# A change to a kernel

A Trainium2 kernel in raw Bass. Each change is traced through the code before it is run; then its result is given, and at the end why.

## The inputs

From the reference program:

~~~python
kernel_name = 'mk_audio_tower_d1_tok_audfeat512_r4_8caf32'
~~~

The reference program's inputs, by name, type and shape:

~~~text
x: float32 [16, 375, 64]
L0_tok_kernel: float32 [9, 64, 128]
L0_tok_bias: float32 [128]
L0_attn_Wq: float32 [128, 128]
L0_attn_bq: float32 [128]
L0_attn_Wk: float32 [128, 128]
L0_attn_bk: float32 [128]
L0_attn_Wo: float32 [128, 128]
L0_attn_bo: float32 [128]
L0_attn_gamma: float32 [128]
L0_attn_beta: float32 [128]
L0_ffn_Wq: float32 [512, 128]
L0_ffn_bq: float32 [512]
L0_ffn_ln_g: float32 [64]
L0_ffn_ln_b: float32 [64]
L0_ffn_keys0: float32 [64, 32]
L0_ffn_keys1: float32 [64, 32]
L0_ffn_expert_down: float32 [4096, 128]
L0_ffn_expert_up: float32 [4096, 128]
~~~

## The kernel

This version passes the check below. Parts that the changes do not touch are left out, as marked.

~~~python
import numpy as np
import concourse.bass as bass
from concourse import mybir
from concourse.alu_op_type import AluOpType as ALU
from contextlib import ExitStack
B, L, C = 16, 375, 64
TAPS, D = 9, 128
T = L - TAPS + 1
NT = 124
OFF = [0, 122, T - NT]
FIRST = [0, 2, OFF[1] + NT - OFF[2]]
KEYS = [OFF[1], OFF[2] - OFF[1], NT]
RADII = [24 // 2, 168 // 2, 180 // 2]
XT = L // 3
H, QD, HALF, PK, TOP = 8, 64, 32, 64, 16
CELLS = [(a, c) for a in range(TOP) for c in range(TOP) if (a + 1) * (c + 1) <= TOP]
NC = len(CELLS)
PAIRS = H // 2
# ... lines 19 to 26 left out
SCORE_SCALE = 1.0 / float(np.sqrt(np.float32(D)))
# ... lines 28 to 52 left out
def build(nc, x, tok_kernel, tok_bias, wq, bq, wk, bk, wo, bo, gamma, beta, fwq, fbq, lng, lnb,
# ... lines 54 to 58 left out
    with ctx:
        def sb(name, shape, dt=f32):
            return ctx.enter_context(nc.sbuf_tensor(name, shape, dt))
        def sem(name):
            return ctx.enter_context(nc.semaphore(name))
        def col(v):
            return v.rearrange("(p a) -> p a", a=1)
# ... lines 66 to 70 left out
        id16 = sb("id16", [128, 128], f16)
# ... lines 72 to 80 stand in the diff
        power = sb("power", [128, 2, 16])
# ... lines 82 to 85 left out
        vecs = sb("vecs", [128, 4 * D + 2 * QD])
        tokb, bob, gam, bet = (vecs[0:NT, i * D:(i + 1) * D] for i in range(4))
# ... lines 88 to 96 stand in the diff
        wgk = sb("wgk", [D, PAIRS, 4 * PK])
        bias_row = sb("bias_row", [1, H * QD])
        bias96 = sb("bias96", [96, 3 * H * QD], bf16)
        bias9T = sb("bias9T", [128, PAIRS, H + 1])
# ... lines 101 to 149 left out
        hn = sb("hn", [NT, 3, D])
# ... lines 151 to 160 stand in the diff
        scores = [sb(f"scores{p}", [NT, H, 2, PK]) for p in range(2)]
# ... lines 162 to 191 left out
        bias9, bias9k = bias_parts3[0][:, 0:H * QD], bias_parts3[0][:, H * QD:3 * H * QD]
        banks3 = ctx.enter_context(nc.psum_tensor("banks3", [128, 3 * 512], f32))
        bankA, bankB, bankC = (banks3[:, i * 512:(i + 1) * 512] for i in range(3))
# ... lines 195 to 200 stand in the diff
        ffn = bankM[0:NT, 512:512 + D]
        turn_in, conv_in, attn_in, ffn_in = (sem(f"{n}_in") for n in ("turn", "conv", "attn", "ffn"))
        zeroed = sem("zeroed")
# ... lines 204 to 210 stand in the diff
        x_turned = sem("x_turned")
# ... lines 212 to 250 left out
        q_done = sem("q_done")
# ... lines 252 to 262 stand in the diff
        vals_scaled = sem("vals_scaled")
# ... lines 264 to 288 left out
        def linker(eng, s, per, call):
            count = [0]
            def link(ins, wait=True):
                count[0] += 1
                assert count[0] <= per
                ins.then_inc(s, 1)
                if wait:
                    eng.wait_ge(s, per * call + count[0])
            return link
        def wait(eng, s, value):
            if not isinstance(value, int) or value > 0:
                eng.wait_ge(s, value)
# ... lines 301 to 308 left out
            def tile(self, t):
                return 3 * self.b + t
            def slot(self, t):
                return (self.par + t) % 2
        def do(step, c, *rest):
            if c.exists:
                step(c, *rest)
        def at(c, b):
            return isinstance(c.j, int) and c.b == b
        def at_most(value, top):
            return min(value, top) if isinstance(value, int) else value
        def high(v):
            return v.bitcast(bf16)[..., 1::2]
# ... lines 322 to 338 left out
        attn_loads += [(wq_sb[:, :], wq), (wk_sb[:, :], wk), (bq_sb[:, :], col(bq)), (bk_sb[:, :], col(bk)), (wo_sb[:, :], wo)]
        ffn_loads = [(fwq_in[:, :, :], fwq.rearrange("(k p) d -> p k d", p=128)), (fbq_row, row(fbq)),
# ... lines 341 to 346 stand in the diff
        @block.sync
        def _(sp):
            def load_x(c):
                b = c.b
                wait(sp, x_turned, b - 1)
                x_b, slot = batch(x, b), x_in[c.par]
                sp.dma_start(slot[:, :, 0, :], x_b[0:L, :].rearrange("(t p) c -> p t c", t=3)).then_inc(x_loaded[c.par], 16)
                sp.dma_start(slot[:, 0:2, 1, :], x_b[1:1 + 2 * XT, :].rearrange("(t p) c -> p t c", t=2)).then_inc(x_loaded[c.par], 16)
                sp.dma_start(slot[0:XT - 1, 2, 1, :], x_b[1 + 2 * XT:L, :]).then_inc(x_loaded[c.par], 16)
            def store(c, t):
# ... lines 357 to 359 left out
                sp.dma_start(batch(out, b)[OFF[t] + f:OFF[t] + NT, :], o_sb[f:NT, t, :]).then_inc(stored[t], 16)
            def start():
                sp.dma_start(id32[:, :], ident).then_inc(turn_in, 16)
                sp.wait_ge(setup_pool, 1)
                load_x(Batch(0, 0))
                for dst, src in attn_loads:
                    sp.dma_start(dst, src).then_inc(attn_in, 16)
                for dst, src in ffn_loads:
                    sp.dma_start(dst, src).then_inc(ffn_in, 16)
# ... lines 369 to 377 stand in the diff
                for r in range(3):
                    for i in range(3):
                        at = 32 * r + (H + 1) * i
                        sp.dma_start(bias_in[at:at + H + 1, :], bias_parts3[r]).then_inc(bias_sent, 16)
# ... lines 382 to 396 left out
        def _(pool):
# ... lines 398 to 417 left out
            def other_masks():
                pool.wait_ge(masks_ready, 1)
                for t in range(3):
                    for w in range(3):
                        lo, hi = band(t, w)
                        last = g.affine_select(out=masks[t, w][:, :], in_=masks[t, w][:, :], compare_op=ALU.is_ge, fill=NEG,
# ... lines 424 to 430 stand in the diff
                g.memset(std3[:, H:H + 1], 1.0)
                for j in range(SHIFTS):
                    last = g.memset(digit_bias[:, j:j + 1], -(EL - 1) / 2.0 / EL - VALUES * j)
                last.then_inc(setup_pool, 1)
                pool.wait_ge(setup_dve, 2)
                link = linker(pool, setup_key, 2, 0)
                link(g.tensor_scalar(key_n[:, :], key_n[:, :], 1.0e-24, None, ALU.max))
                link(g.tensor_tensor(key_n[:, :], key_n[:, :], power[0:PK, 0, 0:2], ALU.pow))
            def p1_windows(c):
                b = c.b
                link = linker(pool, sq_win_ready, 3, b)
# ... lines 442 to 446 left out
            def p1_norm(c):
                b = c.b
                link = linker(pool, wnorm_ready, 2, b)
# ... lines 450 to 471 left out
            def p1_sbias(c, t):
# ... lines 473 to 476 left out
            def p1_xb(c):
# ... lines 478 to 481 left out
            def p1_h(c):
                b = c.b
                link = linker(pool, h_ready, 3, b)
# ... lines 485 to 488 left out
                link(g.tensor_tensor(h[c.par][:, :, :], h[c.par][:, :, :], h0[:, :, :], ALU.add), wait=False)
            def q_std(c, t):
                n = c.tile(t)
# ... lines 492 to 503 stand in the diff
                wait(pool, vals_scaled, 2 * (n - 1))
                g.tensor_tensor(qscale[c.slot(t)][:, :, :].rearrange("p h s -> p (h s)"), nmx[:, :, :].rearrange("p h s -> p (h s)"),
# ... lines 506 to 537 left out
            def select(c, t):
# ... lines 539 to 542 left out
                g.tensor_tensor(wcell[:, 2, :, :], taken[:, :, :], ce[:, :, :], ALU.mult).then_inc(weights, 1)
                pool.wait_ge(exp_ready, n + 1)
                g.tensor_tensor(wsel[:, :, :], taken[:, :, :], cx[:, :, :], ALU.mult).then_inc(weights, 1)
            def normalise(c, t):
# ... lines 547 to 549 left out
                g.tensor_tensor(wn[:, :, :], wsel[:, :, :], wrec[:, :].unsqueeze(2).to_broadcast([NT, H, NC]), ALU.mult).then_inc(weights, 1)
                pool.wait_ge(whigh_ready, n + 1)
# ... lines 552 to 566 stand in the diff
                do(p1_h, c + 1)
                do(rank_sums, c, 1, 0)
                do(p1_rstd, c + 1, 2)
                do(p1_norm, c + 2)
                do(rank_sums, c, 1, 1)
                do(rank_sums, c, 1, 2)
# ... lines 573 to 590 stand in the diff
        @block.scalar
        def _(act):
# ... lines 593 to 604 left out
            def copy_keys():
                act.wait_ge(setup_pe, 3)
                a.activation(wg_rows[:, :, :].rearrange("p k d -> p (k d)"), bankS[:, 0:PAIRS * D], ACT.Copy).then_inc(setup_act, 1)
                act.wait_ge(setup_pe, 4)
                a.activation(key_bd[:, :], bankQ[:, 0:4 * PK], ACT.Copy).then_inc(setup_act, 1)
                act.wait_ge(setup_pe, 5)
                a.activation(bias9T[:, :, :].rearrange("p k n -> p (k n)"), bankM[:, 0:PAIRS * (H + 1)], ACT.Copy).then_inc(setup_act, 1)
            def copy_products():
                act.wait_ge(setup_pe, 6)
# ... lines 614 to 619 stand in the diff
                act.wait_ge(bias_sent, 160)
                a.activation(bias96[:, :], high(bias_in), ACT.Copy).then_inc(setup_act, 1)
            def p1_xT(c):
# ... lines 623 to 626 left out
                a.activation(xT[:, :], bankA[:, 0:L], ACT.Copy).then_inc(xT_ready, 1)
# ... lines 628 to 694 left out
            def p1_axT(c, t):
# ... lines 696 to 705 left out
            def q_gelu(c, low):
# ... lines 707 to 711 left out
                for q in range(TG):
                    last = a.activation(into[:, :, q], of[:, :, q], ACT.Gelu, scale=own_sb[:, q:q + 1])
# ... lines 714 to 735 stand in the diff
                wait(act, ranked, 16 * (n - 1))
                a.activation(scores[c.slot(t)][:, :, :, :].rearrange("p h s e -> p (h s e)"), bankS[0:NT, :], ACT.Copy)\
                 .then_inc(scores_ready, 1)
            def index_floats(c, t):
# ... lines 740 to 742 left out
                a.activation(idxf[c.slot(t)][:, :, :, :], idx[c.slot(t)][:, :, :, :], ACT.Copy, scale=1.0 / WSCALE).then_inc(idxf_ready, 1)
            def cell_exp(c, t):
# ... lines 745 to 748 left out
            def best_exps(c, t):
# ... lines 750 to 752 left out
            def mark(c, t):
# ... lines 754 to 761 left out
            def cells_T(c, t):
# ... lines 763 to 769 left out
            def merged_weights(c, t):
# ... lines 771 to 775 left out
                for j in range(SHIFTS):
                    last = a.activation(eh[:, j, :, :], merged[:, :, 2 * NT:3 * NT], ACT.Identity, bias=digit_bias[:, j:j + 1], scale=1.0 / EL)
                last.then_inc(high_ready, 1)
# ... lines 779 to 856 stand in the diff
# ... lines 857 to 859 left out
            def turn_weights():
# ... lines 861 to 863 left out
                last.then_inc(setup_pe, 1)
                e.transpose(bankM[:, 0:128], down_in[:, :], id32[:, :]).then_inc(setup_pe, 1)
            def key_products():
# ... lines 867 to 878 left out
                last.then_inc(setup_pe, 1)
                pe.wait_ge(setup_act, 5)
                for k in range(PAIRS):
                    last = e.matmul(bankS[:, k * 4 * PK:(k + 1) * 4 * PK], wg_rows[:, k, :], key_bd[:, :], start=True, stop=True)
                last.then_inc(setup_pe, 1)
# ... lines 884 to 889 stand in the diff
                pe.wait_ge(x_loaded[c.par], 48 * (c.j + 1))
# ... lines 891 to 894 left out
            def p1_conv(c):
# ... lines 896 to 904 left out
            def p1_sum_sq(c):
# ... lines 906 to 962 left out
            def p1_wo(c, t):
# ... lines 964 to 972 left out
# ... lines 973 to 979 stand in the diff
            def q_product(c, t):
# ... lines 981 to 1026 stand in the diff
                    part = bankS[0:NT, k * 512:(k + 1) * 512]
                    e.matmul(part, hnT[c.par][:, t, :], wgk[:, 2 * k:2 * k + 2, :].rearrange("p k n -> p (k n)"), start=True, stop=False)
                    last = e.matmul(part, std96T[:, :], bias96[:, (1 + k) * H * QD:(2 + k) * H * QD], start=False, stop=True)
                last.then_inc(scored, 1)
            def turn_cells(c, t):
# ... lines 1032 to 1035 left out
                for i in range(3 * PAIRS):
                    k, part = i // 3, i % 3
# ... lines 1038 to 1040 left out
            def merge_cells(c, t):
# ... lines 1042 to 1062 left out
            def experts_out(c, t):
                m = c.tile(t)
                pe.wait_ge(prod_ready, m + 1)
                for l in range(EL):
# ... lines 1067 to 1132 stand in the diff
            v = nc.vector
# ... lines 1134 to 1146 left out
            def key_norms():
                dve.wait_ge(ffn_in, FFN_LOADED)
                setup_link(v.tensor_tensor(key_sq[:, :, :], key_in[:, :, :], key_in[:, :, :], ALU.mult))
                setup_link(v.tensor_reduce(out=key_n[:, :], in_=key_sq[:, :, :], axis=X, op=ALU.add))
            def centred_weights():
                dve.wait_ge(setup_act, 2)
                for wt, mean in ((fwqT[:, :], fmean[:, :]), (fbq_row, bmean[:, :])):
                    w3 = wt.rearrange("p (h q) -> p h q", h=H)
                    setup_link(v.tensor_reduce(out=mean, in_=w3, axis=X, op=ALU.add))
                    setup_link(v.tensor_scalar(mean, mean, 1.0 / QD, None, ALU.mult))
                    setup_link(v.tensor_tensor(w3, w3, mean.unsqueeze(2).to_broadcast([w3.shape[0], H, QD]), ALU.subtract))
                dve.wait_ge(setup_act, 3)
                for q in range(TG):
                    last = v.tensor_copy(down_x[:, :, :, q], downT[:, :].rearrange("p (h l) -> p l h", l=EL))
                setup_link(last)
                gain, bias = (vecs[:, 4 * D + i * QD:4 * D + (i + 1) * QD] for i in range(2))
                setup_link(v.tensor_tensor(wgT[:, :].rearrange("p (h q) -> p h q", h=H), fwqT[:, :].rearrange("p (h q) -> p h q", h=H),
                                           gain.unsqueeze(1).to_broadcast([D, H, QD]), ALU.mult))
                setup_link(v.tensor_tensor(bias9[0:H, :].rearrange("p (h q) -> p h q", h=H), id32[0:H, 0:H].unsqueeze(2).to_broadcast([H, H, QD]),
                                           bias[0:H, :].unsqueeze(1).to_broadcast([H, H, QD]), ALU.mult))
                setup_link(v.tensor_tensor(bias_row[:, :].rearrange("p (h q) -> p h q", h=H), fbq_row.rearrange("p (h q) -> p h q", h=H),
# ... lines 1168 to 1181 stand in the diff
                        last = v.tensor_scalar(key_z[:, k, HALF * k:HALF * (k + 1)], key_in[:, s, :], key_n[:, s:s + 1], None, ALU.mult)
# ... lines 1183 to 1189 stand in the diff
            def p1_wsq(c):
# ... lines 1191 to 1194 left out
            def p1_tscale(c):
                b = c.b
                link = linker(dve, tscale_ready, 2, b)
# ... lines 1198 to 1201 left out
            def p1_stats(c, i):
# ... lines 1203 to 1227 left out
            def p1_smax(c, t):
# ... lines 1229 to 1234 left out
                for w in range(3):
                    lo, hi = band(t, w)
                    last = v.tensor_tensor_reduce(out=masked[w][:, 0:hi - lo], in0=bankA[0:NT, lo - lo2:hi - lo2], in1=masks[t, w][:, :],
                                                  scale=1.0, scalar=-3.0e38, op0=ALU.add, op1=ALU.max, accum_out=smax[:, w:w + 1])
                last.then_inc(smax_ready, 1)
            def p1_rden(c, t):
# ... lines 1241 to 1244 left out
            def p1_res(c):
# ... lines 1246 to 1249 left out
                v.tensor_tensor(res[:, :, :].rearrange("p t d -> p (t d)"), bankC[0:NT, D:4 * D],
# ... lines 1251 to 1260 stand in the diff
                base = 16 * n + 8 * half + 2 * step
                if half == 0 and step == 0:
                    dve.wait_ge(scores_ready, n + 1)
                    wait(dve, cells_ready, 3 * (n - 1))
                    wait(dve, idxf_ready, n - 1)
                for q in range(2):
                    heads = [(4 * half + 2 * q + i, s) for i in range(2) for s in range(2)]
                    if step > 0:
                        dve.wait_ge(ranked, base - 1 + q)
                    settled(dve, passed_dve)
                    best8 = slice(0, 8) if step < 2 else slice(8, 16)
                    for hd, s in heads:
                        if step % 2 == 0:
                            last = v.max(out=v_[:, hd, s, best8], in_=src[:, hd, s, :])
                        else:
                            last = v.max_index(out=i_[:, hd, s, best8], in_max=v_[:, hd, s, best8], in_values=src[:, hd, s, :])
                    if step == 1:
                        for hd, s in heads:
                            last = v.match_replace(out=src[:, hd, s, :], in_to_replace=v_[:, hd, s, best8], in_values=src[:, hd, s, :], imm_value=NEG)
                    last.then_inc(ranked, 1)
# ... lines 1281 to 1338 left out
            def sum_exps(c, t):
                n = c.tile(t)
                dve.wait_ge(best_exp_ready, n + 1)
                v.tensor_reduce(out=wsum[:, :], in_=best_exp[:, :, :], axis=X, op=ALU.add).then_inc(chosen, 1)
            def invert_sums(c, t):
                n = c.tile(t)
                wait(dve, weights, 4 * n)
# ... lines 1346 to 1363 stand in the diff
                do(rank, c + -1, 1, 1, 2)
# ... lines 1365 to 1449 stand in the diff
_INS = ["x", "L0_tok_kernel", "L0_tok_bias", "L0_attn_Wq", "L0_attn_bq", "L0_attn_Wk", "L0_attn_bk", "L0_attn_Wo", "L0_attn_bo",
        "L0_attn_gamma", "L0_attn_beta", "L0_ffn_Wq", "L0_ffn_bq", "L0_ffn_ln_g", "L0_ffn_ln_b", "L0_ffn_keys0", "L0_ffn_keys1",
        "L0_ffn_expert_down", "L0_ffn_expert_up"]
def kernel(**inputs):
# ... lines 1454 to 1456 left out
    arrays, args = {}, []
# ... lines 1458 to 1464 stand in the diff
    out = nc.dram_tensor("out_0", (B, T, D), mybir.dt.float32, kind="ExternalOutput").ap()
# ... lines 1466 to 1468 left out
~~~

## The check

Each version is built for the chip and then run in the instruction-level simulator with its race detector on. The run must end, and the outputs must be finite and agree with the reference within bounds. A version can fail by a data race, a semaphore race, a deadlock, NaN or inf, wrong values, a read of memory that it has not written, or a refusal by the build. The simulator fills memory that was never written with NaN and refuses most reads of bytes that still belong to an earlier tile.

## Change 1, to the kernel above

~~~diff
--- before.py
+++ after.py
@@ -72,9 +72,11 @@
         idb = sb("idb", [128, 128], bf16)
         merge_sb = sb("merge_sb", [2 * NC, 2 * SLOTS], f16)
         own_sb = sb("own_sb", [128, TG])
-        blocks_sb = sb("blocks_sb", [128, 6])
+        blocks_sb = sb("blocks_sb", [128, 7])
+        gain_col, bias_col = sb("gain_col", [128, 1]), sb("bias_col", [128, 1])
+        q_sum_w = sb("q_sum_w", [128, 10])
+        q_lin = sb("q_lin", [D, 20])
         ones = sb("ones", [128, 128])
-        ones3 = sb("ones3", [3, NT], bf16)
         third = sb("third", [128, 1])
         eps3, tiny3, minus_scale = sb("eps3", [NT, 3]), sb("tiny3", [NT, 3]), sb("minus_scale", [NT, 3])
         digit_bias = sb("digit_bias", [128, SHIFTS])
@@ -88,9 +90,6 @@
         fbq_row = fbq_in[:, :]
         fwq_in = sb("fwq_in", [128, 4, D])
         fwqT = sb("fwqT", [D, H * QD])
-        fbq3 = sb("fbq3", [3, H * QD], bf16)
-        fbq_part = sb("fbq_part", [1, 2, H * QD], bf16)
-        fbq_rest = sb("fbq_rest", [1, 2, H * QD])
         eps8, guard8 = sb("eps8", [NT, H]), sb("guard8", [NT, H])
         wgT = sb("wgT", [D, H * QD])
         wg_rows = sb("wg_rows", [128, PAIRS, D])
@@ -151,10 +150,13 @@
         hnT = [sb(f"hnT{p}", [D, 3, NT]) for p in range(2)]
         act_g = [sb(f"act_g{p}", [128, 3, NG, EL, TG]) for p in range(2)]
         sqT = sb("sqT", [128, PAIRS * NT])
+        half_sums = sb("half_sums", [NT, PAIRS, 8])
+        nlin = sb("nlin", [NT, H, 2])
         qvar = sb("qvar", [NT, H])
         std3 = sb("std3", [NT, 32])
         std96T = sb("std96T", [96, NT], bf16)
         qguard = sb("qguard", [NT, H])
+        nss = sb("nss", [NT, H, 2])
         nmx = sb("nmx", [NT, H, 2])
         qscale = [sb(f"qscale{p}", [NT, H, 2]) for p in range(2)]
         val_s = sb("val_s", [NT, H, 2, TOP])
@@ -195,6 +197,7 @@
         bankQ = ctx.enter_context(nc.psum_tensor("bankQ", [128, 512], f32))
         bankS = ctx.enter_context(nc.psum_tensor("bankS", [128, 1024], f32))
         bankM = ctx.enter_context(nc.psum_tensor("bankM", [128, 1024], f32))
+        q_sums_ps = bankQ[0:NT, 0:10 * PAIRS].rearrange("p (k c) -> p k c", c=10)
         wcT_ps = bankS[0:2 * NC, :].bitcast(f16).rearrange("p (k n) -> p k n", k=2)
         merged = bankM[:, :].rearrange("p (k n) -> p k n", k=2)
         coef = bankM[:, 0:NG * EL * TG].rearrange("p (g l t) -> p g l t", g=NG, l=EL)
@@ -204,7 +207,6 @@
         masks_ready = sem("masks_ready")
         setup_pool, setup_dve, setup_act, setup_pe = (sem(f"setup_{e}") for e in ("pool", "dve", "act", "pe"))
         passed_dve, passed_pool = sem("passed_dve"), sem("passed_pool")
-        setup_fbq, fbq_spread = sem("setup_fbq"), sem("fbq_spread")
         setup_key = sem("setup_key")
         setup_parts, bias_sent = sem("setup_parts"), sem("bias_sent")
         x_loaded = [sem(f"x_loaded{p}") for p in range(2)]
@@ -252,11 +254,11 @@
         squared = sem("squared")
         qsum_done = sem("qsum_done")
         qvar_ready = sem("qvar_ready")
-        squared2 = sem("squared2")
+        lin_done = sem("lin_done")
+        sums_ready = sem("sums_ready")
         std_ready = sem("std_ready")
         std_turned = sem("std_turned")
         stdT_ready = sem("stdT_ready")
-        q2_done = sem("q2_done")
         nss_ready = sem("nss_ready")
         nmx_ready = sem("nmx_ready")
         qscale_ready = sem("qscale_ready")
@@ -341,6 +343,8 @@
                      (vecs[:, 4 * D:4 * D + QD], every(lng)), (vecs[:, 4 * D + QD:4 * D + 2 * QD], every(lnb)),
                      (key_in[:, 0, :], keys0), (key_in[:, 1, :], keys1), (down_in[:, :], down[0:128, :]),
                      (own_sb[:, :], own), (blocks_sb[:, :], blocks), (merge_sb[:, :], merge)]
+        for i in range(2):
+            ffn_loads += [(gain_col[i * QD:(i + 1) * QD, :], col(lng)), (bias_col[i * QD:(i + 1) * QD, :], col(lnb))]
         for t in range(TG):
             ffn_loads.append((up_x[t:128:TG, :, :], up[0:128, :].rearrange("(h l) o -> h l o", l=EL)))
         ATTN_LOADED, FFN_LOADED = 16 * len(attn_loads), 16 * len(ffn_loads)
@@ -369,9 +373,6 @@
             def spread():
                 sp.wait_ge(setup_dve, 12)
                 sp.dma_start(bias9[H:H + 1, :], bias_row[:, :]).then_inc(bias_sent, 16)
-                sp.wait_ge(setup_fbq, 5)
-                for k in range(2):
-                    sp.dma_start(fbq3[1 + k:2 + k, :], fbq_part[0:1, k, :]).then_inc(fbq_spread, 16)
             def send_parts():
                 sp.wait_ge(setup_parts, 2)
                 sp.wait_ge(zeroed, 2)
@@ -424,7 +425,6 @@
                                                base=OFF[t] - lo + RADII[w], pattern=[[-1, hi - lo]], channel_multiplier=1)
                 last.then_inc(masks_ready, 1)
             def setup_ffn():
-                g.memset(ones3[:, :], 1.0)
                 g.memset(eps8[:, :], 1.0e-5)
                 g.memset(guard8[:, :], 1.0e-24)
                 g.memset(std3[:, H + 1:32], 0.0)
@@ -492,12 +492,24 @@
                 link = linker(pool, std_ready, 4, n)
                 pool.wait_ge(qvar_ready, n + 1)
                 wait(pool, std_turned, n)
+                wait(pool, nss_ready, 2 * n)
                 wait(pool, nmx_ready, n)
                 link(g.tensor_tensor(std3[:, 0:H], qvar[:, :], power[0:NT, 1, 0:H], ALU.pow))
                 for i in range(2):
                     part, rest = std3[:, i * (H + 1):(i + 1) * (H + 1)], std3[:, (i + 1) * (H + 1):(i + 2) * (H + 1)]
                     link(g.tensor_tensor(rest, part, high(part), ALU.subtract), wait=i == 0)
                 link(g.tensor_tensor(qguard[:, :], qvar[:, :], guard8[:, :], ALU.mult), wait=False)
+            def q_nss(c, t):
+                n = c.tile(t)
+                link = linker(pool, nss_ready, 2, n)
+                pool.wait_ge(sums_ready, n + 1)
+                pool.wait_ge(std_ready, 4 * n + 1)
+                wait(pool, nmx_ready, n)
+                by_pair = lambda v: v.rearrange("p (k h) s -> p k h s", h=2)
+                lin, squares = (half_sums[:, :, i:i + 4].rearrange("p k (h s) -> p k h s", s=2) for i in (4, 0))
+                std = std3[:, 0:H].rearrange("p (k h) -> p k h", h=2).unsqueeze(3).to_broadcast([NT, PAIRS, 2, 2])
+                link(g.tensor_tensor(by_pair(nlin[:, :, :]), lin, std, ALU.mult))
+                link(g.tensor_tensor(by_pair(nss[:, :, :]), by_pair(nlin[:, :, :]), squares, ALU.add), wait=False)
             def q_scale(c, t):
                 n = c.tile(t)
                 pool.wait_ge(nmx_ready, n + 1)
@@ -552,15 +564,13 @@
                 pool.wait_ge(weights, 4 * n + 3)
                 g.tensor_tensor(wcell[:, 1, :, :], wn[:, :, :], wcell[:, 0, :, :], ALU.subtract).then_inc(weights, 1)
             def body(c):
-                do(q_std, c, 1)
-                do(p1_xb, c + 1)
-                do(p1_sbias, c + 1, 2)
                 do(rank_sums, c, 0, 0)
                 do(rank_sums, c, 0, 1)
+                do(p1_windows, c + 2)
                 do(rank_sums, c, 0, 2)
+                do(q_nss, c, 1)
                 do(q_scale, c, 1)
                 do(select, c, 0)
-                do(p1_windows, c + 2)
                 do(normalise, c, 0)
                 do(p1_rstd, c + 1, 1)
                 do(q_std, c, 2)
@@ -573,18 +583,23 @@
                 do(p1_h0, c + 2)
                 do(q_std, c + 1, 0)
                 do(p1_rstd, c + 2, 0)
+                do(select, c, 1)
+                do(q_nss, c, 2)
                 do(q_scale, c, 2)
-                do(select, c, 1)
+                if at(c, -2):
+                    other_masks()
+                    setup_ffn()
                 do(normalise, c, 1)
                 do(rank_sums, c, 2, 0)
                 do(rank_sums, c, 2, 1)
+                do(p1_sbias, c + 2, 0)
+                do(q_nss, c + 1, 0)
                 do(q_scale, c + 1, 0)
-                if at(c, -2):
-                    other_masks()
-                    setup_ffn()
+                do(p1_xb, c + 2)
                 do(rank_sums, c, 2, 2)
-                do(p1_sbias, c + 2, 0)
                 do(p1_sbias, c + 2, 1)
+                do(q_std, c + 1, 1)
+                do(p1_sbias, c + 2, 2)
                 do(select, c, 2)
                 do(normalise, c, 2)
             run(pool, start, body, lambda: None)
@@ -614,6 +629,9 @@
                 a.activation(wgk[:, :, :].rearrange("p k n -> p (k n)"), bankS[:, :], ACT.Copy).then_inc(setup_act, 1)
                 act.wait_ge(setup_pe, 7)
                 a.activation(bias9k, bankM[0:H + 1, 0:4 * PAIRS * PK], ACT.Copy).then_inc(setup_act, 1)
+                act.wait_ge(setup_pe, 8)
+                a.activation(q_lin[:, :], bankQ[:, 0:20], ACT.Copy).then_inc(setup_act, 1)
+                a.activation(bias9[:, 0:4 * PAIRS], bankQ[0:H + 1, 20:20 + 4 * PAIRS], ACT.Copy, scale=blocks_sb[0:H + 1, 6:7]).then_inc(setup_act, 1)
                 act.wait_ge(ffn_in, FFN_LOADED)
                 act.wait_ge(setup_pool, 3)
             def copy_parts():
@@ -714,22 +732,25 @@
                 last.then_inc(gelu_done, 1)
             def q_squares(c, t):
                 n = c.tile(t)
-                act.wait_ge(q_done, n + 1)
-                a.activation(sqT[:, :], bankQ[:, 0:PAIRS * NT], ACT.Square, scale=QD ** -0.5).then_inc(squared, 1)
+                for k in range(PAIRS):
+                    act.wait_ge(q_done, PAIRS * n + k + 1)
+                    a.activation(sqT[:, k * NT:(k + 1) * NT], bankQ[:, k * NT:(k + 1) * NT], ACT.Square, bias=q_lin[:, 16 + k:17 + k]).then_inc(squared, 1)
             def q_var(c, t):
                 n = c.tile(t)
                 act.wait_ge(qsum_done, n + 1)
                 wait(act, std_ready, 4 * n)
-                a.activation(qvar[:, :], bankQ[0:NT, 0:H], ACT.Identity, bias=eps8[:, 0:1]).then_inc(qvar_ready, 1)
+                a.activation(qvar[:, :].rearrange("p (k h) -> p k h", h=2), q_sums_ps[:, :, 0:2], ACT.Identity, bias=eps8[:, 0:1]).then_inc(qvar_ready, 1)
             def q_stdT(c, t):
                 n = c.tile(t)
                 act.wait_ge(std_turned, n + 1)
                 wait(act, scored, n)
-                a.activation(std96T[:, :], bankQ[0:96, 0:NT], ACT.Copy).then_inc(stdT_ready, 1)
-            def q_norms(c, t):
-                n = c.tile(t)
-                act.wait_ge(q2_done, n + 1)
-                a.activation(sqT[:, :], bankQ[:, 0:PAIRS * NT], ACT.Square).then_inc(squared2, 1)
+                wait(act, lin_done, n)
+                a.activation(std96T[:, :], bankQ[0:96, NT:2 * NT], ACT.Copy).then_inc(stdT_ready, 1)
+            def q_halves(c, t):
+                n = c.tile(t)
+                act.wait_ge(lin_done, n + 1)
+                wait(act, nss_ready, 2 * n)
+                a.activation(half_sums[:, :, :], q_sums_ps[:, :, 2:10], ACT.Copy).then_inc(sums_ready, 1)
             def q_scores(c, t):
                 n = c.tile(t)
                 act.wait_ge(scored, n + 1)
@@ -779,78 +800,78 @@
                 a.activation(expert[:, :, :], merged[:, :, 2 * NT:3 * NT], ACT.Copy).then_inc(high_ready, 1)
                 a.activation(wm[:, :, :, :].rearrange("p k s n -> p k (s n)"), merged[:, :, 0:2 * NT], ACT.Copy).then_inc(wm_ready, 1)
             def body(c):
-                do(q_squares, c, 1)
+                do(best_exps, c + -1, 2)
+                do(p1_probs, c + 1, 0)
+                do(p1_diag, c + 1, 0)
                 if not at(c, 0):
                     do(q_scores, c, 0)
+                do(cell_exp, c + -1, 2)
+                do(q_squares, c, 1)
+                do(q_var, c, 1)
                 do(mark, c + -1, 2)
-                do(p1_diag, c + 1, 0)
-                do(q_var, c, 1)
-                do(weight_high, c + -1, 2)
                 do(p1_probs, c + 1, 1)
                 do(p1_attnT, c + 1, 0)
+                do(p1_diag, c + 1, 1)
+                do(q_stdT, c, 1)
+                do(p1_xT, c + 2)
+                do(p1_axT, c + 1, 0)
+                do(weight_high, c + -1, 2)
+                do(p1_probs, c + 1, 2)
+                do(p1_attnT, c + 1, 1)
+                do(q_halves, c, 1)
                 do(cells_T, c + -1, 2)
-                do(p1_diag, c + 1, 1)
-                do(p1_axT, c + 1, 0)
-                do(q_stdT, c, 1)
-                do(p1_probs, c + 1, 2)
-                do(q_norms, c, 1)
-                do(p1_attnT, c + 1, 1)
+                do(p1_diag, c + 1, 2)
                 do(index_floats, c, 0)
+                do(p1_axT, c + 1, 1)
                 do(merged_weights, c + -1, 2)
+                do(best_exps, c, 0)
                 do(q_scores, c, 1)
-                do(p1_diag, c + 1, 2)
-                do(best_exps, c, 0)
+                do(mark, c, 0)
                 do(cell_exp, c, 0)
-                do(p1_axT, c + 1, 1)
-                do(mark, c, 0)
                 do(p1_attnT, c + 1, 2)
-                do(p1_xT, c + 2)
-                do(q_squares, c, 2)
                 do(p1_axT, c + 1, 2)
+                do(weight_high, c, 0)
                 if at(c, -1):
                     copy_keys()
-                do(weight_high, c, 0)
+                do(q_squares, c, 2)
                 do(q_var, c, 2)
                 do(p1_ln, c + 1, 1)
+                do(cells_T, c, 0)
                 if at(c, -1):
                     copy_products()
-                do(cells_T, c, 0)
                 do(p1_convT, c + 2)
                 do(q_stdT, c, 2)
                 do(merged_weights, c, 0)
-                do(q_norms, c, 2)
+                do(q_halves, c, 2)
                 do(p1_ln, c + 1, 2)
                 do(q_scores, c, 2)
+                do(index_floats, c, 1)
                 do(p1_hnT, c + 1)
-                do(index_floats, c, 1)
                 do(p1_tanh, c + 2)
                 do(q_squares, c + 1, 0)
                 do(q_var, c + 1, 0)
-                do(mark, c, 1)
                 if at(c, -1):
                     copy_parts()
                 if at(c, -2):
                     copy_weights()
-                do(q_stdT, c + 1, 0)
                 do(cell_exp, c, 1)
                 do(best_exps, c, 1)
+                do(mark, c, 1)
+                do(q_stdT, c + 1, 0)
                 do(p1_ln, c + 2, 0)
-                do(q_norms, c + 1, 0)
-                do(p1_xlT, c + 2)
+                do(q_halves, c + 1, 0)
                 do(weight_high, c, 1)
-                do(q_gelu, c + 1, 0)
-                do(p1_qk, c + 2)
-                do(q_gelu, c + 1, 1)
-                do(cells_T, c, 1)
                 if at(c, -1):
                     q_scores(c + 1, 0)
+                do(q_gelu, c + 1, 0)
+                do(p1_xlT, c + 2)
+                do(cells_T, c, 1)
+                do(q_gelu, c + 1, 1)
+                do(index_floats, c, 2)
+                do(p1_qk, c + 2)
                 do(q_gelu, c + 1, 2)
-                do(index_floats, c, 2)
                 do(merged_weights, c, 1)
                 do(q_gelu, c + 1, 3)
-                do(cell_exp, c, 2)
-                do(p1_probs, c + 2, 0)
-                do(best_exps, c, 2)
             run(act, start, body, lambda: None)
         @block.tensor
         def _(pe):
@@ -884,6 +905,11 @@
                 pe.wait_ge(setup_act, 6)
                 for k in range(PAIRS):
                     last = e.matmul(bankM[0:H + 1, k * 4 * PK:(k + 1) * 4 * PK], bias9T[:, k, :], key_bd[:, :], start=True, stop=True)
+                last.then_inc(setup_pe, 1)
+                for k in range(PAIRS):
+                    e.matmul(bankQ[:, 4 * k:4 * k + 4], wg_rows[:, k, :], q_sum_w[:, 6:10], start=True, stop=True)
+                    e.matmul(bankQ[:, 16 + k:17 + k], fbq_row[:, k * 128:(k + 1) * 128], ones[0:1, 0:1], start=True, stop=True)
+                    last = e.matmul(bankQ[0:H + 1, 20 + 4 * k:24 + 4 * k], bias9T[:, k, :], q_sum_w[:, 6:10], start=True, stop=True)
                 last.then_inc(setup_pe, 1)
             def p1_turn_x(c):
                 b = c.b
@@ -973,7 +999,7 @@
             def q_inner(c, low):
                 b = c.b
                 if low == 0:
-                    pe.wait_ge(nmx_ready, 3 * b + 1)
+                    pe.wait_ge(sums_ready, 3 * b + 1)
                 wait(pe, gelu_done, EL * b + low)
                 e.matmul(bankQ[:, 0:3 * NT], down_x[:, low, :, :].rearrange("p h t -> p (h t)"),
                          hnT[c.par][:, :, :].rearrange("p t n -> p (t n)"), start=True, stop=True).then_inc(inner_done, 1)
@@ -981,46 +1007,37 @@
                 b, n = c.b, c.tile(t)
                 pe.wait_ge(hnT_ready, b + 1)
                 if at(c, 0):
-                    pe.wait_ge(setup_act, 8)
-                    pe.wait_ge(setup_pool, 3)
-                    pe.wait_ge(fbq_spread, 32)
-                wait(pe, nmx_ready, n)
+                    pe.wait_ge(setup_act, 10)
+                wait(pe, sums_ready, n)
                 if t == 1:
                     pe.wait_ge(gelu_done, EL * (b + 1))
                 for k in range(PAIRS):
-                    e.matmul(bankQ[:, k * NT:(k + 1) * NT], fwqT[:, k * 128:(k + 1) * 128], hnT[c.par][:, t, :], start=True, stop=False)
-                    last = e.matmul(bankQ[:, k * NT:(k + 1) * NT], fbq3[:, k * 128:(k + 1) * 128], ones3[:, :], start=False, stop=True)
-                last.then_inc(q_done, 1)
+                    e.matmul(bankQ[:, k * NT:(k + 1) * NT], fwqT[:, k * 128:(k + 1) * 128], hnT[c.par][:, t, :], start=True, stop=True).then_inc(q_done, 1)
             def q_sums(c, t):
                 n = c.tile(t)
-                pe.wait_ge(squared, n + 1)
                 for k in range(PAIRS):
-                    last = e.matmul(bankQ[0:NT, 2 * k:2 * k + 2], sqT[:, k * NT:(k + 1) * NT], blocks_sb[:, 0:2], start=True, stop=True)
+                    pe.wait_ge(squared, PAIRS * n + k + 1)
+                    last = e.matmul(bankQ[0:NT, 10 * k:10 * k + 6], sqT[:, k * NT:(k + 1) * NT], q_sum_w[:, 0:6], start=True, stop=True)
                 last.then_inc(qsum_done, 1)
             def q_turn_std(c, t):
                 n = c.tile(t)
                 pe.wait_ge(std_ready, 4 * n + 3)
                 for r in range(3):
-                    last = e.matmul(bankQ[32 * r:32 * (r + 1), 0:NT], high(std3[:, :]), idb[0:NT, 0:NT], start=True, stop=True)
+                    last = e.matmul(bankQ[32 * r:32 * (r + 1), NT:2 * NT], high(std3[:, :]), idb[0:NT, 0:NT], start=True, stop=True)
                 last.then_inc(std_turned, 1)
-            def q_second(c, t):
+            def q_linear(c, t):
                 n = c.tile(t)
                 pe.wait_ge(stdT_ready, n + 1)
                 if at(c, 0) and t == 0:
-                    pe.wait_ge(setup_act, 9)
-                for k in range(PAIRS):
-                    e.matmul(bankQ[:, k * NT:(k + 1) * NT], wgT[:, k * 128:(k + 1) * 128], hnT[c.par][:, t, :], start=True, stop=False)
-                    last = e.matmul(bankQ[:, k * NT:(k + 1) * NT], bias96[:, k * 128:(k + 1) * 128], std96T[:, :], start=False, stop=True)
-                last.then_inc(q2_done, 1)
-            def q_half_sums(c, t):
-                n = c.tile(t)
-                pe.wait_ge(squared2, n + 1)
-                for k in range(PAIRS):
-                    last = e.matmul(bankQ[0:NT, 4 * k:4 * k + 4], sqT[:, k * NT:(k + 1) * NT], blocks_sb[:, 2:6], start=True, stop=True)
-                last.then_inc(nss_ready, 1)
+                    pe.wait_ge(setup_act, 11)
+                by_pair = lambda v: v.rearrange("p (k c) -> p k c", c=4)
+                e.matmul(q_sums_ps[:, :, 6:10], hnT[c.par][:, t, :], by_pair(q_lin[:, 0:16]), start=True, stop=False)
+                e.matmul(q_sums_ps[:, :, 6:10], std96T[:, :], by_pair(bias96[:, 0:16]), start=False, stop=True).then_inc(lin_done, 1)
             def q_score(c, t):
                 n = c.tile(t)
                 pe.wait_ge(stdT_ready, n + 1)
+                if at(c, 0) and t == 0:
+                    pe.wait_ge(setup_act, 11)
                 wait(pe, scores_ready, n)
                 wait(pe, wcT_ready, n - 1)
                 for k in range(2):
@@ -1067,66 +1084,63 @@
                     last = e.matmul(ffn, prod[:, l, :], up_x[:, l, :], start=l == 0, stop=l == EL - 1)
                 last.then_inc(ffn_done, 1)
             def body(c):
-                do(p1_scores, c, 2)
+                do(q_linear, c + -1, 1)
+                do(p1_wo, c, 0)
                 do(turn_cells, c + -2, 2)
                 do(experts_out, c + -2, 1)
-                do(q_turn_std, c + -1, 1)
-                do(p1_ax, c, 0)
-                do(p1_turn_attn, c, 1)
-                do(q_second, c + -1, 1)
+                do(p1_ax, c, 1)
                 do(merge_cells, c + -2, 2)
                 do(q_score, c + -1, 1)
-                do(q_half_sums, c + -1, 1)
-                do(p1_wo, c, 0)
-                do(p1_ax, c, 1)
                 do(p1_turn_attn, c, 2)
-                do(p1_turn_x, c + 1)
-                do(q_product, c + -1, 2)
                 do(p1_wo, c, 1)
                 do(p1_ax, c, 2)
+                do(p1_wo, c, 2)
                 do(scatter, c + -2, 2)
-                do(p1_wo, c, 2)
+                do(q_product, c + -1, 2)
                 do(q_sums, c + -1, 2)
                 do(experts_out, c + -2, 2)
+                do(turn_cells, c + -1, 0)
                 if at(c, 0):
                     key_products()
+                do(p1_conv, c + 1)
+                do(p1_sum_sq, c + 1)
                 if at(c, -1):
                     turn_weights()
-                do(turn_cells, c + -1, 0)
-                do(p1_conv, c + 1)
+                do(q_turn_std, c + -1, 2)
                 do(merge_cells, c + -1, 0)
-                do(q_turn_std, c + -1, 2)
-                do(p1_sum_sq, c + 1)
-                do(q_second, c + -1, 2)
+                do(q_linear, c + -1, 2)
                 do(q_score, c + -1, 2)
-                do(q_half_sums, c + -1, 2)
+                do(p1_turn_conv, c + 1)
                 do(p1_turn_hn, c)
-                do(p1_turn_conv, c + 1)
                 do(q_product, c, 0)
                 do(q_sums, c, 0)
                 do(scatter, c + -1, 0)
                 do(q_turn_std, c, 0)
-                do(q_second, c, 0)
+                do(q_linear, c, 0)
                 do(experts_out, c + -1, 0)
-                do(q_half_sums, c, 0)
-                do(p1_turn_xl, c + 1)
-                do(q_inner, c, 0)
-                do(p1_project, c + 1)
-                do(q_inner, c, 1)
                 if at(c, 0):
                     q_score(c, 0)
+                do(q_inner, c, 0)
+                do(p1_turn_xl, c + 1)
+                do(turn_cells, c + -1, 1)
+                do(q_inner, c, 1)
+                do(p1_project, c + 1)
+                do(q_inner, c, 2)
+                do(merge_cells, c + -1, 1)
                 do(p1_scores, c + 1, 0)
-                do(turn_cells, c + -1, 1)
-                do(q_inner, c, 2)
-                do(p1_scores, c + 1, 1)
-                do(merge_cells, c + -1, 1)
                 do(q_inner, c, 3)
                 if not at(c, 0):
                     do(q_score, c, 0)
+                do(p1_scores, c + 1, 1)
                 do(q_product, c, 1)
                 do(q_sums, c, 1)
+                do(p1_turn_attn, c + 1, 0)
+                do(p1_scores, c + 1, 2)
                 do(scatter, c + -1, 1)
-                do(p1_turn_attn, c + 1, 0)
+                do(p1_ax, c + 1, 0)
+                do(p1_turn_x, c + 2)
+                do(q_turn_std, c, 1)
+                do(p1_turn_attn, c + 1, 1)
             run(pe, start, body, lambda: None)
         @block.vector
         def _(dve):
@@ -1168,14 +1182,11 @@
                                            gain[0:1, :].unsqueeze(1).to_broadcast([1, H, QD]), ALU.mult))
                 dve.wait_ge(masks_ready, 2)
             def bias_parts():
-                part = linker(dve, setup_fbq, 5, 0)
-                part(v.tensor_copy(fbq3[0:1, :], fbq_row))
-                part(v.tensor_tensor(fbq_rest[:, 0, :], fbq_row, fbq3[0:1, :], ALU.subtract))
-                part(v.tensor_copy(fbq_part[:, 0, :], fbq_rest[:, 0, :]))
-                part(v.tensor_tensor(fbq_rest[:, 1, :], fbq_rest[:, 0, :], fbq_part[:, 0, :], ALU.subtract))
-                part(v.tensor_copy(fbq_part[:, 1, :], fbq_rest[:, 1, :]))
                 dve.wait_ge(setup_key, 2)
                 dve.wait_ge(zeroed, 2)
+                v.tensor_copy(q_sum_w[:, 0:2], blocks_sb[:, 0:2])
+                v.tensor_scalar(q_sum_w[:, 2:6], blocks_sb[:, 2:6], gain_col[:, 0:1], gain_col[:, 0:1], ALU.mult, ALU.mult)
+                v.tensor_scalar(q_sum_w[:, 6:10], blocks_sb[:, 2:6], bias_col[:, 0:1], 2.0, ALU.mult, ALU.mult)
                 for hd in range(2):
                     for s in range(2):
                         k = 2 * hd + s
@@ -1183,7 +1194,7 @@
                 setup_link(last)
             def split_bias():
                 part = linker(dve, setup_parts, 2, 0)
-                dve.wait_ge(setup_act, 8)
+                dve.wait_ge(setup_act, 10)
                 dve.wait_ge(bias_sent, 16)
                 for r in range(2):
                     part(v.tensor_tensor(bias_parts3[r + 1], bias_parts3[r], high(bias_parts3[r]), ALU.subtract))
@@ -1251,10 +1262,10 @@
                                 xb[:, :, :].rearrange("p t d -> p (t d)"), ALU.add).then_inc(res_ready, 1)
             def q_guard(c, t):
                 n = c.tile(t)
-                dve.wait_ge(nss_ready, n + 1)
+                dve.wait_ge(nss_ready, 2 * (n + 1))
                 dve.wait_ge(std_ready, 4 * (n + 1))
                 wait(dve, qscale_ready, n)
-                v.tensor_tensor(nmx[:, :, :], bankQ[0:NT, 0:2 * H].rearrange("p (h s) -> p h s", s=2), qguard[:, :].unsqueeze(2).to_broadcast([NT, H, 2]), ALU.max).then_inc(nmx_ready, 1)
+                v.tensor_tensor(nmx[:, :, :], nss[:, :, :], qguard[:, :].unsqueeze(2).to_broadcast([NT, H, 2]), ALU.max).then_inc(nmx_ready, 1)
             def rank(c, t, half, step):
                 n = c.tile(t)
                 src, v_, i_ = scores[c.slot(t)], val[c.slot(t)], idx[c.slot(t)]
@@ -1346,18 +1357,15 @@
                 dve.wait_ge(chosen, 10 * n + 9)
                 v.reciprocal(wrec[:, :], wsum[:, :]).then_inc(chosen, 1)
             def body(c):
-                if at(c, -1):
-                    key_norms()
-                do(invert_sums, c + -1, 0)
-                do(rank, c + -1, 1, 0, 0)
-                do(rank, c + -1, 1, 0, 1)
+                do(p1_res, c)
+                do(product, c + -2, 2)
+                do(p1_stats, c, 1)
                 do(rank, c + -1, 1, 0, 2)
-                do(product, c + -2, 2)
-                do(p1_res, c)
-                do(p1_stats, c, 1)
                 do(p1_moments, c, 1)
                 do(rank, c + -1, 1, 0, 3)
                 do(rank, c + -1, 1, 1, 0)
+                if at(c, -1):
+                    key_norms()
                 do(p1_shift, c, 1)
                 do(finish, c + -2, 2)
                 do(rank, c + -1, 1, 1, 1)
@@ -1365,85 +1373,88 @@
                 do(rank, c + -1, 1, 1, 3)
                 do(p1_stats, c, 2)
                 do(p1_moments, c, 2)
+                do(one_low, c + -1, 0)
                 if at(c, 0):
                     split_bias()
                 do(one_high, c + -1, 0, 0)
-                do(one_low, c + -1, 0)
                 do(p1_shift, c, 2)
                 do(p1_wsq, c + 1)
                 do(one_high, c + -1, 0, 1)
+                do(q_guard, c + -1, 2)
                 do(low_weights, c + -1, 0)
-                do(q_guard, c + -1, 2)
+                do(p1_tscale, c + 1)
                 do(rank, c + -1, 2, 0, 0)
-                do(p1_tscale, c + 1)
                 do(choose, c + -1, 1, 0)
                 do(choose, c + -1, 1, 1)
                 do(choose, c + -1, 1, 2)
                 do(choose, c + -1, 1, 3)
                 do(p1_stats, c + 1, 0)
+                do(sum_exps, c + -1, 1)
                 do(p1_moments, c + 1, 0)
                 do(rank, c + -1, 2, 0, 1)
                 do(p1_shift, c + 1, 0)
-                if at(c, -1):
-                    centred_weights()
                 do(product, c + -1, 0)
-                do(sum_exps, c + -1, 1)
+                do(invert_sums, c + -1, 1)
                 do(rank, c + -1, 2, 0, 2)
                 do(rank, c + -1, 2, 0, 3)
-                do(finish, c + -1, 0)
-                do(invert_sums, c + -1, 1)
-                do(q_guard, c, 0)
                 do(rank, c + -1, 2, 1, 0)
                 do(rank, c + -1, 2, 1, 1)
                 do(rank, c + -1, 2, 1, 2)
+                do(q_guard, c, 0)
+                do(finish, c + -1, 0)
                 do(rank, c + -1, 2, 1, 3)
-                do(p1_smax, c + 1, 0)
+                if at(c, 0):
+                    for step in range(4):
+                        rank(c, 0, 0, step)
+                if at(c, -1):
+                    centred_weights()
                 do(choose, c + -1, 2, 0)
                 do(choose, c + -1, 2, 1)
                 do(choose, c + -1, 2, 2)
                 do(choose, c + -1, 2, 3)
                 do(one_high, c + -1, 1, 0)
+                do(p1_smax, c + 1, 0)
                 do(one_low, c + -1, 1)
                 do(one_high, c + -1, 1, 1)
+                do(p1_rden, c + 1, 0)
                 do(low_weights, c + -1, 1)
-                if at(c, 0):
-                    for step in range(4):
-                        rank(c, 0, 0, step)
+                do(p1_smax, c + 1, 1)
                 do(sum_exps, c + -1, 2)
-                do(p1_rden, c + 1, 0)
-                do(p1_smax, c + 1, 1)
-                do(invert_sums, c + -1, 2)
                 if not at(c, 0):
                     do(rank, c, 0, 0, 0)
                     do(rank, c, 0, 0, 1)
-                if not at(c, 0):
-                    do(rank, c, 0, 0, 2)
-                do(product, c + -1, 1)
                 do(p1_rden, c + 1, 1)
+                do(invert_sums, c + -1, 2)
                 do(p1_smax, c + 1, 2)
-                if not at(c, 0):
-                    do(rank, c, 0, 0, 3)
                 if at(c, 0):
                     for step in range(4):
                         rank(c, 0, 1, step)
                 if not at(c, 0):
+                    do(rank, c, 0, 0, 2)
+                if not at(c, 0):
+                    do(rank, c, 0, 0, 3)
+                if not at(c, 0):
                     do(rank, c, 0, 1, 0)
                     do(rank, c, 0, 1, 1)
                     do(rank, c, 0, 1, 2)
-                do(finish, c + -1, 1)
-                do(p1_rden, c + 1, 2)
+                do(product, c + -1, 1)
                 if not at(c, 0):
                     do(rank, c, 0, 1, 3)
+                do(p1_rden, c + 1, 2)
                 do(choose, c, 0, 0)
+                do(finish, c + -1, 1)
                 do(choose, c, 0, 1)
                 do(choose, c, 0, 2)
+                do(choose, c, 0, 3)
                 do(one_high, c + -1, 2, 0)
                 do(one_low, c + -1, 2)
                 do(q_guard, c, 1)
                 do(one_high, c + -1, 2, 1)
-                do(choose, c, 0, 3)
+                do(low_weights, c + -1, 2)
                 do(sum_exps, c, 0)
-                do(low_weights, c + -1, 2)
+                do(rank, c, 1, 0, 0)
+                do(rank, c, 1, 0, 1)
+                do(invert_sums, c, 0)
                 if at(c, -1):
                     bias_parts()
             run(dve, start, body, lambda: None)
@@ -1458,7 +1469,9 @@
     given = [(name, np.ascontiguousarray(inputs[name])) for name in _INS]
     given += [("merge", merge_matrix()), ("identity", np.eye(128, dtype=np.float32)),
               ("own", np.tile(np.eye(TG, dtype=np.float32), (EH, 1))),
-              ("blocks", np.concatenate([np.kron(np.eye(k, dtype=np.float32), np.ones((128 // k, 1), np.float32)) for k in (2, 4)], 1))]
+              ("blocks", np.concatenate([np.kron(np.eye(2, dtype=np.float32), np.full((QD, 1), 1.0 / QD, np.float32)),
+                                         np.kron(np.eye(4, dtype=np.float32), np.ones((HALF, 1), np.float32)),
+                                         np.where(np.arange(128) < H, 0.5, 1.0).astype(np.float32)[:, None]], 1))]
     for name, a in given:
         arrays[f"in_{name}"] = a
         args.append(nc.dram_tensor(f"in_{name}", a.shape, mybir.dt.from_np(a.dtype), kind="ExternalInput").ap())
~~~

### Trace

1. Hunks in order.
- SBUF: `blocks_sb` grows to 7 columns. New are `gain_col`, `bias_col`, `q_sum_w`, `q_lin`, `half_sums`, `nlin`, `nss`; `ones3`, `fbq3`, `fbq_part`, `fbq_rest` go.
- PSUM: `q_sums_ps` views `bankQ[0:NT, 0:40]` as four groups of ten columns.
- Semaphores: `lin_done` and `sums_ready` are new; `squared2`, `q2_done`, `setup_fbq`, `fbq_spread` go.
- SP: four more loads on `ffn_in`; the fbq spread goes.
- Pool: new `q_nss`, an extra wait in `q_std`, new order.
- ACT: two more setup copies; `q_squares` runs per pair; `q_stdT` reads columns NT:2NT; `q_halves` replaces `q_norms`; new order.
- PE: a setup step 8; `q_product` and `q_sums` run per pair; `q_linear` replaces `q_second` and `q_half_sums`; new order.
- DVE: `bias_parts` builds `q_sum_w`; `split_bias` waits for 10; `q_guard` reads `nss`; new order.
- Host: `blocks` holds 1/QD, ones, and a 0.5/1 column.

2. Algebra. The old value is the half sum of (g·q + b·std)². Expanded, it is g²q² + std·(2gbq + b²·std). `q_sum_w[:, 2:6]` gives g², and `[:, 6:10]` gives 2b. `wg_rows` times 2b gives the first term of `lin`. `bias9T` times 2b gives 2b² for rows 0 to 7, halved by column 6 of `blocks_sb`, and 2·g·fbq·b for row 8 at scale 1. `nlin = lin*std` and `nss = nlin + squares` match. The variance uses 1/QD blocks and a fbq bias through `q_lin[:, 16+k]`. Values agree.

3. Layout. `q_sums` writes columns 10k to 10k+5: 0..5, 10..15, 20..25, 30..35. `q_linear` writes 6..9, 16..19, 26..29, 36..39. `half_sums` copies 2:10 of each group, so squares sit at 0:4 and linear terms at 4:8, as `q_nss` slices them. `q_turn_std` writes 124..247, clear of column 39.

4. Written bits. Do the starts in `q_turn_std` and `q_linear` destroy the squares? Per the Trainium skill's PSUM page, a starting matmul clears bits of the bank, not data. `q_linear` then opens one group and closes it with its second matmul, with no start between. The squares remain.

5. Setup counts. ACT's old 8th increment was `bias9k`; the new two are 9 and 10, and `bias96` is 11. `split_bias` waits 10, `q_product` 10, `q_linear` 11. ACT's overwrite of `bias9[:, 0:16]` follows `setup_pe` 8, whose matmuls use `bias9T`, made from the old `bias9` before. The remaining bias columns of `bias96` used by `q_score` start at 512. PE step 8 writes bankQ after `setup_act` 5 and 6, so the key copy is finished.

6. Who writes `q_sum_w` before PE reads it? Three DVE instructions before the `key_z` writes, whose last carries `setup_link`. DVE is strict FIFO, and PE step 8 uses `key_bd`, derived from `key_z`. The exact PE wait is in lines left out. `gain_col` is loaded before `key_norms` passes `FFN_LOADED`, computed from the list length.

7. Tile buffers, for n = 0, 1 and 47. `half_sums`: ACT waits `nss_ready` 2n, i.e. 0, 2, 94. `nss`: Pool waits `nmx_ready` n. `std3`: `q_std` waits `nss_ready` 2n, so the broadcast read has ended; the same wait orders `nlin` for the next tile. `std96T`: ACT waits both `scored` n and `lin_done` n. `q_guard` waits `nss_ready` 2(n+1). Each semaphore has one incrementing engine.

8. Bank Q handoffs after the squares: `q_var` before `std_ready`, before `q_turn_std`; `q_stdT` before `q_linear`; `q_halves` before the next `q_product` through `wait(pe, sums_ready, n)`, and before `q_inner` through `3 * b + 1`. All are whole handoffs.

9. Does the per-pair part keep that? Take n = 0. PE issues the matmul of k = 0 to columns 0..123 and increments `q_done` to 1. ACT waits `PAIRS * n + k + 1` = 1 and reads columns 0..123 of bankQ on 128 partitions. PE meanwhile issues k = 1 to columns 124..247 with no wait in the loop. The bytes are disjoint; the bank and all four quadrants are the same.

10. The second half repeats it. `q_sums` waits `squared` 1 and writes bankQ columns 0..5, while ACT, having `q_done` 2, reads columns 124..247. Column 35 is the highest written, so only squared bytes are overwritten, but the bank is again shared. The removed form had `last.then_inc(q_done, 1)` and one Square over all four pairs, which kept PE and ACT apart. The middle tile n = 24 (values 97..100) and the last, n = 47 (189..192), behave alike.

11. Is disjointness enough? The PSUM page says two different engines on one bank and quadrant collide even at different addresses, with a hardware error and wrong reads. Nothing orders ACT's read of pair 0 against PE's write of pair 1, and with back-to-back matmuls an overlap is near certain.

12. Deadlock over the new order. PE: `q_turn_std(c,1)`, `p1_turn_attn(c+1,1)`, then `q_linear(c,1)`. ACT: `q_stdT(c,1)`, `p1_attnT(c+1,1)`, then `q_halves(c,1)`: consistent. Pool places `q_std(c+1,1)` ahead of `select(c,2)`; ACT's `q_var` comes before `mark(c-1,2)`, so no cycle shows. Pool's `q_nss` precedes `q_scale` in each tile, and DVE's `q_guard` sits between. In the setup, `key_norms` still runs ahead of `centred_weights`, and Pool's `setup_ffn` waits only for it. Bodies of several steps are left out.

13. Weighing. Arithmetic, counts and buffer reuse hold. The one violated rule is the bank sharing in `q_product`/`q_squares`/`q_sums`, met at tile 0. It fails if the race check works by bank; if it works by bytes alone, the version would pass. The forecast is a PSUM bank conflict, with considerable doubt.

Verdict before the run: it fails with a data race (chance of passing: 47 in 100).

### Result

The version failed with a data race.

~~~text
PsumBankConflict: PSUM bank conflict (core 0): Activation READ(bankQ) and the earlier PE WRITE(bankQ) both use PSUM bank 3, partitions 0-31, and nothing orders them: the earlier instruction is PE instruction #111 and engine Activation is only synchronized with PE instructions through #108.
Prior Instruction I-5069 :  PE Matmult out=[dt.float32@bankQ_set+372:[[512, 128], [1, 124]]] in=[dt.float32@hnT0_set:[[372, 128], [1, 124]], dt.float32@fwqT_set+384:[[512, 128], [1, 128]]] start_tensor_calc=True stop_tensor_calc=True tile_size=(128, 128) tile_position=(0, 0)  update:S[q_done]++1
Current Instruction I-2661 : ACT Activation wait:S[q_done]>=1 out=[dt.float32@sqT_set:[[496, 128], [1, 124]]] in=[dt.float32@bankQ_set:[[512, 128], [1, 124]], dt.float32@q_lin_set+16:[[20, 128], [1, 1]], 1, 0] func=ActivationFunctionType.Square  update:S[squared]++1
~~~

## Trying a fix

Steps 9 and 11 found it: the message's prior write, `bankQ_set+372` with `fwqT_set+384`, is pair 3 (PE #111), while `q_done`>=1 covers only pair 0 (#108). Step 10's `squared` wait has the same slip. With all eight banks allocated, whole-tile waits are the repair.

~~~diff
--- before.py
+++ after.py
@@ -733,6 +733,6 @@
             def q_squares(c, t):
                 n = c.tile(t)
+                act.wait_ge(q_done, PAIRS * (n + 1))
                 for k in range(PAIRS):
-                    act.wait_ge(q_done, PAIRS * n + k + 1)
                     a.activation(sqT[:, k * NT:(k + 1) * NT], bankQ[:, k * NT:(k + 1) * NT], ACT.Square, bias=q_lin[:, 16 + k:17 + k]).then_inc(squared, 1)
             def q_var(c, t):
@@ -1016,6 +1016,6 @@
             def q_sums(c, t):
                 n = c.tile(t)
+                pe.wait_ge(squared, PAIRS * (n + 1))
                 for k in range(PAIRS):
-                    pe.wait_ge(squared, PAIRS * n + k + 1)
                     last = e.matmul(bankQ[0:NT, 10 * k:10 * k + 6], sqT[:, k * NT:(k + 1) * NT], q_sum_w[:, 0:6], start=True, stop=True)
                 last.then_inc(qsum_done, 1)
~~~

ACT now starts only after all four products, and PE writes sums only after all four squares, so both bank handoffs are whole. The totals are 4 for n = 0 and 192 for n = 47, which match the four increments per tile. Neither loop waits inside, so no new cycle arises. The failure came early, so a later fault in setup, the new order or left-out bodies may still be hidden; a pass remains likelier. Chance of passing: 80 in 100.

The patched version deadlocked.

~~~text
DeadlockException: Deadlock detected!
simulate(): machine quiescent with 9 timeline(s) still parked — deadlock:
  Core 0: PL waits for DVE, DVE waits for PL.
  The program has branches, so an instruction said to be still to come may never run.
  Core 0: PL is stuck at I-419 (EventSemaphore, just before kernel.py:476): smax_ready (Sem145) is 3 and must be >= 4. DVE I-16142 (ISA, kernel.py:1248) would add 1, but comes 57 instructions after I-10279, where DVE is stuck; 20 more instructions would add to it.
  Core 0: DVE is stuck at I-10279 (EventSemaphore, just before kernel.py:1268): nss_ready (Sem172) is 0 and must be >= 2. PL I-423 (TensorTensor, kernel.py:511) would add 1, but comes 3 instructions after I-419, where PL is stuck; 47 more instructions would add to it.
[cut]
~~~

### A second try, on top of the first

The bank conflict is gone; a deadlock that it hid now shows, in a message that is cut. Pool's wait for `smax_ready` 4 is `p1_sbias(c + 2, 0)`, batch 1, which the change set before `q_nss(c + 1, 0)`. DVE holds `q_guard(c, 0)`, waiting for `nss_ready` 2, before `p1_smax(c + 1, 0)`: a cycle. That `p1_sbias` also precedes `rank_sums(c, 2, 2)`. `q_nss(c, 2)` has the same slip: `q_std(c + 1, 0)` waits for the `nss_ready` count it completes, yet runs earlier on Pool; `select(c, 1)` likely needs `choose`, after `q_guard`. The repair moves three Pool calls: `q_nss(c, 2)` before `p1_h0`, likely dependent on the later `p1_tscale`; `q_nss(c + 1, 0)` behind `normalise(c, 1)`; `p1_sbias` behind all `rank_sums`.

~~~diff
--- before.py
+++ after.py
@@ -581,9 +581,9 @@
                 do(rank_sums, c, 1, 1)
                 do(rank_sums, c, 1, 2)
+                do(q_nss, c, 2)
                 do(p1_h0, c + 2)
                 do(q_std, c + 1, 0)
                 do(p1_rstd, c + 2, 0)
                 do(select, c, 1)
-                do(q_nss, c, 2)
                 do(q_scale, c, 2)
                 if at(c, -2):
@@ -591,11 +591,11 @@
                     setup_ffn()
                 do(normalise, c, 1)
+                do(q_nss, c + 1, 0)
                 do(rank_sums, c, 2, 0)
                 do(rank_sums, c, 2, 1)
-                do(p1_sbias, c + 2, 0)
-                do(q_nss, c + 1, 0)
                 do(q_scale, c + 1, 0)
                 do(p1_xb, c + 2)
                 do(rank_sums, c, 2, 2)
+                do(p1_sbias, c + 2, 0)
                 do(p1_sbias, c + 2, 1)
                 do(q_std, c + 1, 1)
~~~

Each `q_nss` now comes before the Pool steps that wait for DVE work behind its `q_guard`, and before the next tile's `q_std`. ACT's `q_halves` precedes `weight_high(c, 1)`, so `q_nss(c + 1, 0)` after `normalise(c, 1)` waits for nothing new. Counts are unchanged. The risk is another cycle through left-out waits, such as those of `p1_xb`, `p1_windows` or `rank_sums`, or a value or race fault not yet reached. A pass is somewhat likelier than not. Chance of passing: 66 in 100.

The patched version passed the check.

The run confirms that no bank conflict or deadlock remains in the simulator; the patched version was not run on a chip. The patch cures both faults. It gives up the overlap of PE and ACT between pairs in `bankQ`; the per-pair increments stay. No run tested the three Pool moves singly, and the exact places rest partly on guesses at left-out lines: `select`'s need of `choose`, and `p1_h0`'s of `p1_tscale`.

## Why change 1 failed

By the Trainium skill's PSUM page, two engines on one bank and quadrant collide even at disjoint columns; a chip would be exposed too. `last.then_inc(q_done, 1)` and one Square kept them apart.

The second rule: on an in-order queue, a wait cannot end if its increment stands behind it, directly or through another engine's wait. Before, PE's `q_half_sums` raised `nss_ready`, so `q_guard` needed no later Pool step.

The trace in hindsight. The forecast of a PSUM bank conflict was right, and steps 9 to 11 decided it. Step 11 names pair 1's write; the message names pair 3's, which the same missing order leaves open. The result settles step 13's doubt: bytes that differ did not save the version.

Step 12's "no cycle shows" is false, and so are step 13's "The one violated rule" and its "if it works by bytes alone, the version would pass": the Pool order would still have deadlocked. The second run deadlocked between Pool and DVE. Printed lines were enough to find one such fault: `q_std(c + 1, 0)` waits for `nss_ready` at 2n, a count that `q_nss(c, 2)`, later on the same queue, has to complete. Step 7 recounts that wait for buffer reuse, but does not set it against the new order.

Step 6 says that PE step 8 uses `key_bd`, which is false: its matmuls read `wg_rows`, `fbq_row`, `ones`, `bias9T` and `q_sum_w`. The order still follows indirectly, because PE issues step 8 after `pe.wait_ge(setup_act, 5)`, which covers the `key_bd` copy; the PE lines that lead from `key_z` to `key_bd` are left out.

The recount holds: waits 1, 97..100 and 189..192, and highest `q_sums` column 35. "near certain" in step 11 is a guess about timing. The patched version leaves the algebra, layout and setup counts of steps 2 to 5 as they were, and it passed.

To carry over. When a change splits one handoff of a PSUM bank into per-slice increments, check whether the producer still writes that bank while the consumer reads an earlier slice. Disjoint columns do not separate two engines in the same bank and quadrant. When a change moves a producer to another engine's queue, set each wait on its count, and each wait that stands ahead of the producer on its new queue, against the new order of the queues involved.
